# A change to a kernel

A Trainium2 kernel in Tile for eight cores. Each change is traced through the code before it is run; then its result is given, and at the end why.

## The inputs

From the reference program:

~~~python
kernel_name = 'mk_decoder_postln_d1_seqx_r4_5f543e'
~~~

The reference program's inputs, by name, type and shape, before any split over the cores:

~~~text
x: bfloat16 [4, 512, 512]
ctx_2048: bfloat16 [4, 512, 512]
L0_attn_Wq: bfloat16 [512, 512]
L0_attn_Wk: bfloat16 [512, 512]
L0_attn_Wv: bfloat16 [512, 512]
L0_attn_Wp: bfloat16 [512, 512]
L0_xattn_w: bfloat16 [512]
L0_xattn_u: bfloat16 [512]
L0_ffn_gate_w: bfloat16 [1408, 512]
L0_ffn_up_w: bfloat16 [1408, 512]
L0_ffn_down_w: bfloat16 [512, 1408]
L0_ffn_gate_s: bfloat16 [1408]
L0_ffn_up_s: bfloat16 [1408]
L0_ffn_down_s: bfloat16 [512]
~~~

## The kernel

This version passes the check below.

~~~python
import functools
from contextlib import ExitStack
import concourse.bass as bass
import concourse.tile as tile
from concourse import mybir
from concourse.libnrt import (
    TRN2_NUM_CORES_PER_NODE,
    PhysicalAddress,
    get_dma_mask_from_physical,
    logical_to_physical_core_id,
)
F32 = mybir.dt.float32
BF16 = mybir.dt.bfloat16
F16 = mybir.dt.float16
I16 = mybir.dt.int16
ALU = mybir.AluOpType
ACTF = mybir.ActivationFunctionType
AX = mybir.AxisListType
ET = mybir.EngineType
NODE = TRN2_NUM_CORES_PER_NODE
GROUP = [list(range(8))]
H16 = 1536.0
LN127 = 4.844187086458591
SQ32 = 5.656854249492381
EPS = 1e-5
EPSQ = EPS / 127.0
RSCALE = -0.6931471805599453 / 128.0
RBIAS = 0.6931471805599453 * (127.0 - 0.0430)
def input_shard_spec():
    batch = ("core_a", "core_b")
    return {
        "x": (batch, None, None),
        "ctx_2048": (batch, None, "hbm"),
        "L0_xattn_w": ("hbm",),
        "L0_xattn_u": ("hbm",),
        "L0_ffn_gate_w": ("hbm", batch),
        "L0_ffn_up_w": ("hbm", batch),
        "L0_ffn_down_w": (("core_a", "core_b", "hbm"), None),
        "L0_ffn_down_s": (("core_a", "core_b", "hbm"),),
    }
@functools.cache
def core_plan(node_id_4):
    phys_of = [logical_to_physical_core_id(lg, node_id_4, trn_type="TRN2") for lg in range(NODE)]
    progs = {}
    for lg, ps in enumerate(phys_of):
        progs[ps] = (lg % 8, phys_of[lg ^ 1], phys_of[lg - lg % 8])
    return tuple(progs[p] for p in range(NODE))
def engines_for(src, dst, count, taken=0):
    free = get_dma_mask_from_physical(src, dst) & ~taken
    mine = [e for e in range(16) if free >> e & 1][:count]
    assert len(mine) == count
    return sum(1 << e for e in mine)
def kernel(tc, ins, outs):
    nc = tc.nc
    out = outs[0]
    same = core_plan(0) == core_plan(1)
    st = ExitStack()
    sb = st.enter_context(tc.sbuf_pool(name="sb", bufs=1))
    wk = st.enter_context(tc.sbuf_pool(name="wk", bufs=2))
    ps = st.enter_context(tc.psum_pool(name="ps", bufs=1))
    def psml(dt=F32, n=512):
        return ps.tile([128, n], dt, tag="sml", bufs=2, name="psml")
    gT = sb.tile([128, 8, 704], BF16, name="gT")
    uT = sb.tile([128, 8, 704], BF16, name="uT")
    dT = sb.tile([128, 8, 704], BF16, name="dT")
    yall = [sb.tile([128, 2, 256], BF16, name=f"yall{g}") for g in range(2)]
    kbuf = sb.tile([128, 2, 512], F16, name="kbuf")
    yfull = sb.tile([128, 2, 2, 2, 128], BF16, name="yfull")
    fin = [sb.tile([128, 8, 512], BF16, name=f"fin{t}") for t in range(2)]
    cc = st.enter_context(
        tc.collective(
            replica_groups=GROUP,
            shared_outs=[x[:] for x in (gT, uT, dT, *yall, kbuf, yfull, *fin)],
            sems=15,
        )
    )
    early = tc.sbuf_pool(name="early", bufs=1)
    ea = early.__enter__()
    psearly = tc.psum_pool(name="psearly", bufs=1)
    pse = psearly.__enter__()
    def pqk():
        return pse.tile([128, 512], F32, tag="qk", bufs=4, name="pqk")
    def pw(dt=F32, n=512):
        return pse.tile([128, n], dt, tag="w", bufs=2, name="pw")
    xv = ins["x"][0].rearrange("(n p) c -> p n c", p=128)
    xt = ea.tile([128, 4, 512], BF16, name="xt")
    nc.sync.dma_start(out=xt[:, 0:2, :], in_=xv[:, 0:2, :])
    nc.sync.dma_start(out=xt[:, 2:4, :], in_=xv[:, 2:4, :])
    pid = nc.sync.partition_id()
    j = pid % 2
    W = {}
    for nm in ("Wq", "Wk", "Wv"):
        wv = ins["L0_attn_" + nm].rearrange("(n p) c -> p n c", p=128)
        t = ea.tile([128, 4, 512], BF16, name=nm)
        nc.sync.dma_start(out=t[:, 0:2, :], in_=wv[:, bass.ds(j * 2, 2), :])
        nc.sync.dma_start(out=t[:, 2:4, :], in_=wv[:, bass.ds(2 - j * 2, 2), :])
        W[nm] = t
    wp = sb.tile([128, 4, 512], BF16, name="wp")
    nc.sync.dma_start(out=wp[:], in_=ins["L0_attn_Wp"].rearrange("(n p) c -> p n c", p=128))
    W["Wp"] = wp
    gw = ea.tile([128, 2, 6, 128], BF16, name="gw")
    for i, nm in enumerate(("gate", "up")):
        src = ins[f"L0_ffn_{nm}_w"]
        nc.sync.dma_start(out=gw[:, i, 0:5, :], in_=src[0:640, :].rearrange("(n p) c -> p n c", p=128))
        nc.sync.dma_start(out=gw[0:64, i, 5, :], in_=src[640:704, :])
    dw = ea.tile([64, 1408], BF16, name="dw")
    nc.sync.dma_start(out=dw[:], in_=ins["L0_ffn_down_w"][:, :])
    dscol = sb.tile([64, 1], BF16, name="dscol")
    nc.sync.dma_start(out=dscol[:], in_=ins["L0_ffn_down_s"].rearrange("(p o) -> p o", o=1))
    srow = sb.tile([22, 128], BF16, name="srow")
    nc.sync.dma_start(out=srow[0:11, :], in_=ins["L0_ffn_gate_s"].rearrange("(n p) -> n p", p=128))
    nc.sync.dma_start(out=srow[11:22, :], in_=ins["L0_ffn_up_s"].rearrange("(n p) -> n p", p=128))
    wurow = sb.tile([4, 128], BF16, name="wurow")
    nc.sync.dma_start(out=wurow[0:2, :], in_=ins["L0_xattn_w"].rearrange("(n p) -> n p", p=128))
    nc.sync.dma_start(out=wurow[2:4, :], in_=ins["L0_xattn_u"].rearrange("(n p) -> n p", p=128))
    ctxt = ea.tile([128, 4, 256], BF16, name="ctxt")
    nc.sync.dma_start(out=ctxt[:], in_=ins["ctx_2048"][0].rearrange("(n p) c -> p n c", p=128))
    xown = sb.tile([128, 2, 512], BF16, name="xown")
    for t in range(2):
        nc.sync.dma_start(out=xown[:, t : t + 1, :], in_=xv[:, bass.ds(j + 2 * t, 1), :])
    st.enter_context(tc.manual_schedule(engines={ET.PE, ET.Activation, ET.DVE, ET.Pool}))
    def ident(dt, val, name):
        t = sb.tile([128, 128], dt, name=name)
        nc.gpsimd.memset(t[:], 0.0)
        nc.gpsimd.affine_select(
            out=t[:], in_=t[:], pattern=[[-1, 128]], compare_op=ALU.not_equal, fill=val, base=0, channel_multiplier=1
        )
        return t
    onesb = sb.tile([128, 128], BF16, name="onesb")
    nc.gpsimd.memset(onesb[:], 1.0)
    ones512 = ea.tile([128, 512], BF16, name="ones512")
    nc.gpsimd.memset(ones512[:], 1.0)
    idh = ident(F16, 1.0, "idh")
    idb = ident(BF16, 1.0, "idb")
    ones32 = sb.tile([128, 128], F32, name="ones32")
    nc.gpsimd.memset(ones32[:], 1.0)
    onesh = sb.tile([128, 1], F16, name="onesh")
    nc.gpsimd.memset(onesh[:], 1.0)
    cb = sb.tile([128, 3], F32, name="cb")
    for i, v in enumerate((-H16, -0.5, RBIAS)):
        nc.gpsimd.memset(cb[:, i : i + 1], v)
    c_nh, c_mhalf, c_rb = (cb[:, i : i + 1] for i in range(3))
    warm = sb.tile([128, 1], F32, name="warm")
    nc.scalar.activation(warm[:], cb[:, 1:2], ACTF.Exp)
    qk = sb.tile([128, 4, 2, 8, 64], BF16, name="qk")
    nc.gpsimd.memset(qk[:, :, :, :, 32:64], 0.0)
    nc.gpsimd.memset(qk[:, :, 1, :, 32:34], 1.0)
    vaug = sb.tile([128, 4, 8, 33], BF16, name="vaug")
    nc.gpsimd.memset(vaug[:], 0.0)
    neg128 = sb.tile([128, 128], BF16, name="neg128")
    nc.gpsimd.memset(neg128[:], -128.0)
    xs = sb.tile([128, 4], F32, name="xs")
    xa = sb.tile([128, 4], F32, name="xa")
    xq = ea.tile([128, 4, 512], F16, name="xq")
    xT = ea.tile([128, 4, 512], BF16, name="xT")
    def x_scale():
        for h2 in (slice(0, 2), slice(2, 4)):
            nc.vector.tensor_reduce(xs[:, h2], xt[:, h2, :], axis=AX.X, op=ALU.max, apply_absolute_value=True)
        nc.vector.tensor_scalar(xs[:], xs[:], EPS, None, op0=ALU.max)
        nc.vector.reciprocal(xa[:], xs[:])
        nc.vector.tensor_scalar(xa[:], xa[:], 127.0, None, op0=ALU.mult)
        for t in range(4):
            nc.vector.tensor_scalar(xq[:, t, :], xt[:, t, :], xa[:, t : t + 1], H16, op0=ALU.mult, op1=ALU.add)
    def x_transpose(t):
        pt = psml(F16, 512)
        for c in range(4):
            nc.tensor.transpose(pt[:, c * 128 : (c + 1) * 128], xq[:, t, c * 128 : (c + 1) * 128], idh[:])
        nc.scalar.activation(
            xT[:, :, t * 128 : (t + 1) * 128], pt[:].rearrange("p (c k) -> p c k", c=4), ACTF.Identity, bias=c_nh
        )
    wsum = sb.tile([128, 4], F32, name="wsum")
    ws = sb.tile([128, 4], F32, name="ws")
    wrs = sb.tile([128, 4], F32, name="wrs")
    wT = ea.tile([128, 4, 768], BF16, name="wT")
    wpT = sb.tile([128, 4, 512], BF16, name="wpT")
    c3 = [sb.tile([128, 4, 2 - i], F32, name=f"c3{i}") for i in range(2)]
    names = ("Wq", "Wk", "Wv", "Wp")
    tots = {}
    def wsum_act(i):
        scr = ea.tile([128, 2048], BF16, name="scr")
        nc.scalar.activation(
            scr[:], W[names[i]][:].rearrange("p a b -> p (a b)"), ACTF.Abs, accum_out=wsum[:, i : i + 1]
        )
    def wsum_act_end(i):
        p1 = pw()
        nc.tensor.matmul(p1[:, 0:1], lhsT=ones32[:], rhs=wsum[:, i : i + 1], start=True, stop=True)
        tots[i] = p1[:, 0:1]
        if i == 3:
            nc.scalar.copy(wrs[:, 3:4], p1[:, 0:1])
            tots[i] = wrs[:, 3:4]
    def wsum_and(i):
        wabs = ea.tile([128, 2048], BF16, name="wabs")
        flat = W[names[i]][:].rearrange("p a b -> p (a b)")
        nc.vector.tensor_scalar(wabs[:].bitcast(I16), flat.bitcast(I16), 0x7FFF, None, op0=ALU.bitwise_and)
        return wabs
    def wsum_mm(i, wabs):
        p1 = pw()
        for k in range(4):
            nc.tensor.matmul(p1[:], lhsT=onesb[:], rhs=wabs[:, k * 512 : (k + 1) * 512], start=k == 0, stop=k == 3)
        tots[i] = p1
    def wsum_pe_end(i):
        nc.vector.tensor_reduce(wsum[:, i : i + 1], tots[i][:], axis=AX.X, op=ALU.add)
        tots[i] = wsum[:, i : i + 1]
    def ternary(i, ntiles):
        one = slice(i, i + 1)
        nc.vector.tensor_scalar(ws[:, one], tots[i], 1.0 / (512 * 512), EPS, op0=ALU.mult, op1=ALU.max)
        nc.vector.reciprocal(wrs[:, one], ws[:, one])
        if i < 3:
            nc.vector.tensor_scalar(c3[i // 2][:, :, i % 2], xs[:], ws[:, one], 1.0 / 127.0**2, op0=ALU.mult, op1=ALU.mult)
        src = W[names[i]][:, 0:ntiles, :]
        if i == 3:
            ti, tw = src.bitcast(I16), src
        else:
            ti = ea.tile([128, 2, 512], I16, bufs=2, name="wi")[:]
            tw = ea.tile([128, 2, 512], BF16, bufs=2, name="tw")[:]
        nc.vector.tensor_scalar(ti, src, wrs[:, one], 1.0, op0=ALU.mult, op1=ALU.min)
        nc.vector.tensor_scalar(tw, ti, -1.0, None, op0=ALU.max)
        return tw
    def w_transpose(i, tw):
        pt = pw(BF16, 1024)
        pv = pt[:].rearrange("p (c o) -> p c o", c=4)
        for c in range(4):
            for o in range(2):
                nc.tensor.transpose(pv[:, c, o * 128 : (o + 1) * 128], tw[:, o, c * 128 : (c + 1) * 128], idb[:])
        if i == 1:
            nc.scalar.copy(wT[:, 0:2, 256:512], pv[:, 0:2, :])
            return lambda: nc.vector.tensor_copy(wT[:, 2:4, 256:512], pv[:, 2:4, :])
        nc.scalar.copy(wT[:, :, i * 256 : (i + 1) * 256], pv)
    def wp_transpose(tw, cp):
        pt = psml(BF16, 1024)
        pv = pt[:].rearrange("p (c o) -> p c o", c=2)
        for c in range(2):
            for o in range(4):
                cs = slice((2 * cp + c) * 128, (2 * cp + c + 1) * 128)
                nc.tensor.transpose(pv[:, c, o * 128 : (o + 1) * 128], tw[:, o, cs], idb[:])
        nc.vector.tensor_copy(wpT[:, 2 * cp : 2 * cp + 2, :], pv)
    qT = sb.tile([128, 4, 512], BF16, name="qT")
    kT = sb.tile([128, 4, 512], BF16, name="kT")
    pv_of = {}
    def head_scales(m, tp, lo, nw_, tag):
        n = 8 * nw_
        cbc = c3[lo // 2][:, 2 * tp : 2 * tp + 2, :].rearrange("p t w -> p (t w)").unsqueeze(2)
        cbc = cbc.to_broadcast([128, 2 * nw_, 8])
        d, rm, a = (wk.tile([128, 2, n], F32, name=x + tag) for x in ("d", "rm", "a"))
        v = {x: y[:].rearrange("p t (w h) -> p (t w) h", w=nw_) for x, y in (("m", m), ("d", d), ("rm", rm), ("a", a))}
        return a, d, [
            lambda: nc.vector.tensor_tensor(v["d"], v["m"], cbc, op=ALU.mult),
            lambda: nc.vector.tensor_scalar(d[:], d[:], EPSQ, None, op0=ALU.max),
            lambda: nc.vector.reciprocal(rm[:], d[:]),
            lambda: nc.vector.scalar_tensor_tensor(v["a"], v["rm"], 127.0, cbc, op0=ALU.mult, op1=ALU.mult),
        ]
    def qk_mm(t):
        sp = pqk()
        for c in range(4):
            nc.tensor.matmul(
                sp[:], lhsT=xT[:, c, t * 128 : (t + 1) * 128], rhs=wT[:, c, 0:512], start=c == 0, stop=c == 3
            )
        return sp
    def qk_max(m, sp, k):
        nc.vector.tensor_reduce(
            m[:, k, :], sp[:].rearrange("p (h d) -> p h d", d=32), axis=AX.X, op=ALU.max, apply_absolute_value=True
        )
    tis = {}
    def qk_round(t, sp, a):
        tis[t] = ea.tile([128, 16, 32], I16, bufs=4, name="ti")
        nc.vector.tensor_tensor(
            tis[t][:], sp[:].rearrange("p (h d) -> p h d", d=32),
            a[:, t % 2, :].unsqueeze(2).to_broadcast([128, 16, 32]), op=ALU.mult,
        )
    def qk_deq(t, w, d, eng):
        hh = slice(8 * w, 8 * w + 8)
        eng.tensor_tensor(
            qk[:, t, w, :, 0:32], tis[t][:, hh, :], d[:, t % 2, hh].unsqueeze(2).to_broadcast([128, 8, 32]),
            op=ALU.mult,
        )
    def qk_transpose(t, w):
        dst = (qT, kT)[w]
        pt = psml(BF16, 512)
        for hp in range(4):
            nc.tensor.transpose(
                pt[:, hp * 128 : (hp + 1) * 128],
                qk[:, t, w, 2 * hp : 2 * hp + 2, :].rearrange("p h d -> p (h d)"), idb[:],
            )
        nc.scalar.copy(dst[:, :, t * 128 : (t + 1) * 128], pt[:].rearrange("p (i k) -> p i k", i=4))
    vss = [ea.tile([128, 2, 8, 32], F32, name=f"vs{tp}") for tp in range(2)]
    def v_mm(tp):
        sp = pw()
        for t in range(2):
            for c in range(4):
                nc.tensor.matmul(
                    sp[:, t * 256 : (t + 1) * 256], lhsT=xT[:, c, (2 * tp + t) * 128 : (2 * tp + t + 1) * 128],
                    rhs=wT[:, c, 512:768], start=c == 0, stop=c == 3,
                )
        nc.scalar.copy(vss[tp][:].rearrange("p t h d -> p (t h d)"), sp[:])
    def v_quant(tp):
        m = wk.tile([128, 2, 8], F32, name="mv")
        a, d, steps = head_scales(m, tp, 2, 1, "v")
        def finish():
            tv = ea.tile([128, 2, 8, 32], I16, name="tv")
            nc.gpsimd.tensor_tensor(tv[:], vss[tp][:], a[:].unsqueeze(3).to_broadcast([128, 2, 8, 32]), op=ALU.mult)
            nc.gpsimd.tensor_tensor(
                vaug[:, 2 * tp : 2 * tp + 2, :, 0:32], tv[:], d[:].unsqueeze(3).to_broadcast([128, 2, 8, 32]),
                op=ALU.mult,
            )
        return [
            lambda: nc.vector.tensor_reduce(m[:], vss[tp][:], axis=AX.X, op=ALU.max, apply_absolute_value=True),
            *steps, finish,
        ]
    mine = [ea.tile([128, 704], BF16, name=f"mine{i}") for i in range(3)]
    mps = {}
    def ffn_weights(i):
        if i < 2:
            pt = psml(BF16, 1024)
            for n in range(6):
                rows = 128 if n < 5 else 64
                nc.tensor.transpose(pt[:, n * 128 : n * 128 + rows], gw[0:rows, i, n, :], idb[0:rows, 0:rows])
            mps[i] = [(pt, 0, 704)]
        else:
            dscf = sb.tile([64, 1], F32, name="dscf")
            nc.gpsimd.tensor_copy(dscf[:], dscol[:])
            dsdiag = sb.tile([64, 64], BF16, name="dsdiag")
            nc.gpsimd.tensor_tensor(dsdiag[:], idb[0:64, 0:64], dscf[:].to_broadcast([64, 64]), op=ALU.mult)
            mps[i] = []
            for lo, hi in ((0, 6), (6, 11)):
                pt = psml(F32, 512)
                for n in range(lo, hi):
                    nc.tensor.matmul(
                        pt[:, (n - lo) * 64 : (n - lo + 1) * 64], lhsT=dw[:, n * 128 : (n + 1) * 128], rhs=dsdiag[:],
                        start=True, stop=True,
                    )
                mps[i].append((pt, lo * 64, hi * 64))
    def ffn_copy(i):
        for pt, lo, hi in mps[i]:
            nc.scalar.copy(mine[i][:, lo:hi], pt[:, 0 : hi - lo])
    def ffn_bcast(i):
        dst = (gT, uT, dT)[i]
        inc = cc.remote_dma_broadcast_einops(dst[:], mine[i][:], remote_sem=cc.sems[i], repeat="R p f -> S p R f")
        cc.wait_inc(cc.sems[i], inc, acquire=[dst[:]])
    scol = sb.tile([128, 22], F32, name="scol")
    wu = sb.tile([128, 4], F32, name="wu")
    nw = sb.tile([128, 2], F32, name="nw")
    vT = sb.tile([128, 2, 512], BF16, name="vT")
    def small_prep():
        pt = psml(BF16, 1024)
        nc.tensor.transpose(pt[:, 0:22], srow[:], idb[0:22, 0:22])
        nc.tensor.transpose(pt[:, 32:36], wurow[:], idb[0:4, 0:4])
        nc.scalar.copy(scol[:], pt[:, 0:22])
        nc.scalar.copy(wu[:], pt[:, 32:36])
        nc.gpsimd.tensor_scalar(nw[:], wu[:, 0:2], -1.0, 0.0, op0=ALU.mult, op1=ALU.add)
        pt = psml(BF16, 1024)
        for c in range(2):
            for t in range(4):
                nc.tensor.transpose(
                    pt[:, c * 512 + t * 128 : c * 512 + (t + 1) * 128], ctxt[:, t, c * 128 : (c + 1) * 128], idb[:]
                )
        nc.scalar.copy(vT[:].rearrange("p c t -> p (c t)"), pt[:])
    def pmx(dt=F32, n=1024):
        return psl.tile([128, n], dt, tag="mx", bufs=2, name="pmx")
    def pst(dt=F32, n=512):
        return psl.tile([128, n], dt, tag="st", bufs=2, name="pst")
    def arms(engines=(ET.Pool,)):
        for arm in tc.SwitchCoreId(list(engines), n=NODE if same else 4 * NODE):
            yield arm.pa.phys, core_plan(arm.node_id_4 & 1 if not same else 0)[arm.pa.phys]
    def xfer(dst_phys, mask, sem, src, dst):
        pa = PhysicalAddress.from_phys(dst_phys)
        return bass.RemoteDMATransfer(
            dma_engine_mask=mask, srcs=[src], dsts=[bass.Dst(dst, rid=pa.rid, pnc=pa.pnc, write_sem=sem.sem)],
            alu_op=bass.HOSTGEN_ALU_COPY,
        )
    yd = sb.tile([128, 4, 256], BF16, name="yd")
    yT = sb.tile([128, 2, 512], BF16, name="yT")
    qTm = sb.tile([128, 4, 512], BF16, name="qTm")
    hs = (slice(0, 64), slice(64, 128))
    nms = {}
    small = []
    def run_small(n=1):
        for _ in range(min(n, len(small))):
            small.pop(0)()
    sps_of = {}
    def s_mm(i, times=1):
        hp, t = divmod(i, 4)
        sps_of[i] = pmx()
        for i_ in [0, 1] * times:
            nc.tensor.matmul(
                sps_of[i][:, i_ * 512 : (i_ + 1) * 512], lhsT=qT[hs[i_], hp, t * 128 : (t + 1) * 128],
                rhs=kT[hs[i_], hp, :], start=True, stop=True,
            )
    def max_step(i):
        hp, t = divmod(i, 4)
        if t == 0:
            nms[hp] = wk.tile([128, 2, 4], F32, name="nm")
        nc.vector.tensor_reduce(
            nms[hp][:, :, t], sps_of[i][:].rearrange("p (i k) -> p i k", i=2), axis=AX.X, op=ALU.max, negate=True
        )
    def max_end(hp):
        nm = nms[hp]
        mv = qk[:, :, 0, 2 * hp : 2 * hp + 2, :].rearrange("p t i d -> p i t d")
        nc.vector.tensor_scalar(mv[:, :, :, 32], nm[:], LN127 * SQ32, None, op0=ALU.add)
        run_small()
        nc.vector.scalar_tensor_tensor(
            mv[:, :, :, 33], nm[:], LN127 * SQ32, mv[:, :, :, 32], op0=ALU.add, op1=ALU.subtract
        )
        pt = psml(BF16, 512)
        for t in range(4):
            nc.tensor.transpose(
                pt[:, t * 128 : (t + 1) * 128], qk[:, t, 0, 2 * hp : 2 * hp + 2, :].rearrange("p h d -> p (h d)"),
                idb[:],
            )
        nc.scalar.copy(qTm[:, hp, :], pt[:])
    def st_step(hp, kt):
        e = wk.tile([128, 2, 512], F16, tag="e", bufs=8, name="e")
        sps = [pst() for _ in hs]
        for i in range(2):
            nc.tensor.matmul(
                sps[i][:], lhsT=kT[hs[i], hp, kt * 128 : (kt + 1) * 128], rhs=qTm[hs[i], hp, :], start=True, stop=True
            )
        for i in range(2):
            nc.scalar.activation(e[:, i, :], sps[i][:], ACTF.Exp, scale=1.0 / SQ32)
        r = wk.tile([128, 2, 512], BF16, tag="r", bufs=8, name="r")
        eng = nc.vector if hp == 3 else nc.gpsimd
        eng.tensor_scalar(r[:], e[:], 1.0, 128.0, op0=ALU.mult, op1=ALU.add)
        return e, r
    def pv_step(hp, kt, e, r, yp):
        y4 = yp[:, 0:264].rearrange("p (t i e) -> p t i e", t=4, i=2)
        va = vaug[:, kt, 2 * hp : 2 * hp + 2, :].rearrange("p i e -> p (i e)")
        nc.tensor.matmul(
            yp[:, 0:264].rearrange("p (t f) -> p t f", t=4), lhsT=neg128[:],
            rhs=va.unsqueeze(1).to_broadcast([128, 4, 66]), start=kt == 0, stop=False, skip_group_check=True,
        )
        for t in range(4):
            for i in range(2):
                nc.tensor.matmul(
                    y4[:, t, i, :], lhsT=r[:, i, t * 128 : (t + 1) * 128], rhs=vaug[:, kt, 2 * hp + i, :],
                    start=False, stop=False, skip_group_check=True,
                )
                nc.tensor.matmul(
                    y4[:, t, i, 32:33], lhsT=e[:, i, t * 128 : (t + 1) * 128], rhs=onesh[:],
                    start=False, stop=kt == 3, skip_group_check=True,
                )
    def y_end(hp, yp):
        if hp == 3:
            ys = yp[:, 0:264].rearrange("p (a e) -> p a e", e=33)
        else:
            ys = wk.tile([128, 8, 33], F32, name="ys")
            nc.scalar.copy(ys[:].rearrange("p a e -> p (a e)"), yp[:, 0:264])
        m, thr, d, rm, rsum, dd = (wk.tile([128, 8], F32, name="y" + x) for x in ("m", "thr", "d", "rm", "rsum", "dd"))
        eng = nc.vector if hp >= 2 else nc.gpsimd
        def scale():
            yi = wk.tile([128, 8, 32], I16, name="yi")
            eng.tensor_tensor(yi[:], ys[:, :, 0:32], rm[:].unsqueeze(2).to_broadcast([128, 8, 32]), op=ALU.mult)
            eng.tensor_tensor(
                yd[:, :, 64 * hp : 64 * hp + 64].rearrange("p t (i d) -> p t i d", i=2),
                yi[:].rearrange("p (t i) d -> p t i d", i=2),
                dd[:].rearrange("p (t i) -> p t i", i=2).unsqueeze(3).to_broadcast([128, 4, 2, 32]), op=ALU.mult,
            )
        small.extend([
            lambda: nc.vector.tensor_reduce(m[:], ys[:, :, 0:32], axis=AX.X, op=ALU.max, apply_absolute_value=True),
            lambda: nc.vector.tensor_scalar(thr[:], ys[:, :, 32], EPSQ, None, op0=ALU.mult),
            lambda: nc.vector.scalar_tensor_tensor(d[:], m[:], 1.0 / 127.0, thr[:], op0=ALU.mult, op1=ALU.max),
            lambda: nc.vector.reciprocal(rsum[:], ys[:, :, 32]),
            lambda: nc.vector.reciprocal(rm[:], d[:]),
            lambda: (nc.vector.tensor_tensor(dd[:], d[:], rsum[:], op=ALU.mult), scale()),
        ])
    def y_send(g):
        pt = psml(BF16, 512)
        for t in range(4):
            nc.tensor.transpose(pt[:, t * 128 : (t + 1) * 128], yd[:, t, g * 128 : (g + 1) * 128], idb[:])
        (nc.scalar.copy if g else nc.vector.tensor_copy)(
            yT[:, g, :].rearrange("p (o t k) -> p t o k", o=2, t=2), pt[:].rearrange("p (t o k) -> p t o k", o=2, t=2)
        )
        for me, (rank, mate, root) in arms():
            jj = rank % 2
            m1 = engines_for(me, me, 8)
            m2 = engines_for(me, mate, 8, m1)
            cc.remote_dma_fused([
                xfer(me, m1, cc.sems[3 + g], yT[:, g, 256 * jj : 256 * jj + 256], yall[g][:, jj, :]),
                xfer(mate, m2, cc.sems[3 + g], yT[:, g, 256 - 256 * jj : 512 - 256 * jj], yall[g][:, jj, :]),
            ])
        cc.wait_inc(cc.sems[3 + g], 16, acquire=[yall[g][:]])
    def pe_warm(n, rhs, buf=None):
        pt = (buf or pst)()
        for _ in range(n):
            nc.tensor.matmul(pt[:, 0:512], lhsT=idb[:], rhs=rhs, start=True, stop=True)
    def pe_early(n):
        pt = pqk()
        for _ in range(n):
            nc.tensor.matmul(pt[:], lhsT=onesb[:], rhs=ones512[:], start=True, stop=True)
    pe_early(11)
    x_scale()
    wsum_act(0)
    wand = wsum_and(1)
    x_transpose(0)
    x_transpose(1)
    wsum_act_end(0)
    wsum_mm(1, wand)
    x_transpose(2)
    x_transpose(3)
    twq = ternary(0, 2)
    w_transpose(0, twq)
    pe_early(2)
    wsum_pe_end(1)
    twk = ternary(1, 2)
    wand = wsum_and(2)
    half_copy = w_transpose(1, twk)
    half_copy()
    wsum_act(3)
    wsum_mm(2, wand)
    sps = [qk_mm(t) for t in range(2)]
    wsum_pe_end(2)
    twv = ternary(2, 2)
    w_transpose(2, twv)
    sps += [qk_mm(t) for t in range(2, 4)]
    ms = [wk.tile([128, 2, 16], F32, name="mqk") for _ in range(2)]
    h0 = head_scales(ms[0], 0, 0, 2, "qk")
    h1 = head_scales(ms[1], 1, 0, 2, "qk")
    qk_max(ms[0], sps[0], 0)
    qk_max(ms[0], sps[1], 1)
    h0[2][0]()
    qk_max(ms[1], sps[2], 0)
    h0[2][1]()
    h0[2][2]()
    qk_max(ms[1], sps[3], 1)
    h0[2][3]()
    h1[2][0]()
    qk_round(0, sps[0], h0[0])
    h1[2][1]()
    qk_round(1, sps[1], h0[0])
    h1[2][2]()
    qk_deq(0, 1, h0[1], nc.gpsimd)
    qk_deq(1, 1, h0[1], nc.gpsimd)
    qk_deq(0, 0, h0[1], nc.gpsimd)
    h1[2][3]()
    qk_deq(1, 0, h0[1], nc.gpsimd)
    wsum_act_end(3)
    v_mm(0)
    v_mm(1)
    ffn_weights(0)
    ffn_copy(0)
    qk_transpose(0, 1)
    qk_transpose(0, 0)
    qk_transpose(1, 1)
    qk_transpose(1, 0)
    qk_round(2, sps[2], h1[0])
    qk_round(3, sps[3], h1[0])
    psearly.__exit__(None, None, None)
    psl_ctx = tc.psum_pool(name="pslate", bufs=1, reuse_waits="tile")
    psl = psl_ctx.__enter__()
    qk_deq(2, 1, h1[1], nc.gpsimd)
    qk_deq(3, 1, h1[1], nc.vector)
    qk_deq(2, 0, h1[1], nc.gpsimd)
    qk_deq(3, 0, h1[1], nc.gpsimd)
    qk_transpose(2, 1)
    qk_transpose(3, 1)
    vq = [v_quant(tp) for tp in range(2)]
    vq[0].pop(0)()
    vq[1].pop(0)()
    s_mm(0, 2)
    max_step(0)
    s_mm(1, 2)
    qk_transpose(2, 0)
    qk_transpose(3, 0)
    small.extend(f for pair in zip(*vq) for f in pair)
    ffn_weights(1)
    ffn_copy(1)
    run_small(4)
    s_mm(2)
    max_step(1)
    ffn_weights(2)
    ffn_copy(2)
    run_small(4)
    ffn_bcast(0)
    s_mm(3, 2)
    max_step(2)
    run_small(9)
    ffn_bcast(1)
    ffn_bcast(2)
    s_mm(4, 2)
    max_step(3)
    s_mm(5, 2)
    max_end(0)
    pend = []
    yps = {}
    def pv_next():
        h, k, e, r = pend.pop(0)
        if k == 0:
            yps[h] = psml(F32, 512)
        pv_step(h, k, e, r, yps[h])
        if k == 3:
            y_end(h, yps[h])
    for hp in range(4):
        for kt in range(4):
            i = 4 * hp + kt
            er = st_step(hp, kt)
            if i + 6 < 16:
                s_mm(i + 6, 2 if hp == 0 else 1)
            if hp < 3:
                max_step(i + 4)
            run_small(2 if hp < 3 else 9)
            pend.append((hp, kt, *er))
            if len(pend) > 2:
                pv_next()
            if hp == 3:
                run_small(9)
            if hp == 3 and kt < 2:
                wp_transpose(twp, kt)
            if hp == 3 and kt == 1:
                y_send(0)
            if hp == 3:
                pe_warm(1, qT[:, 0, :], pmx)
            if hp == 1 and kt == 2:
                small_prep()
        if hp < 3:
            max_end(hp + 1)
            if hp == 2:
                run_small(9)
                twp = ternary(3, 4)
                pe_warm(4, qT[:, 0, :], pmx)
    while pend:
        pv_next()
    run_small(9)
    pe_warm(1, qT[:, 0, :])
    pps = [pmx()[:, 0:512] for _ in range(2)]
    def wp_mm(g, t):
        for h in range(2):
            nc.tensor.matmul(
                pps[t], lhsT=yall[g][:, h, t * 128 : (t + 1) * 128], rhs=wpT[:, 2 * h + g, :],
                start=(g, h) == (0, 0), stop=(g, h) == (1, 1),
            )
    for t in range(2):
        wp_mm(0, t)
    y_send(1)
    pe_warm(3, wp[:, 0, :])
    for t in range(2):
        wp_mm(1, t)
    early.__exit__(None, None, None)
    la = st.enter_context(tc.sbuf_pool(name="late", bufs=2, reuse_waits="tile"))
    NM = -1.0 / 512
    def ln_stats(z):
        s6, mv = wk.tile([128, 6], F32, name="s6"), wk.tile([128, 2], F32, name="mv2")
        nc.vector.bn_stats(s6[:], z)
        nc.vector.bn_aggr(mv[:], s6[:])
        nc.vector.tensor_scalar(mv[:, 1:2], mv[:, 1:2], EPS, None, op0=ALU.add)
        rstd = wk.tile([128, 1], F32, name="rstd")
        nc.gpsimd.tensor_tensor(rstd[:], mv[:, 1:2], c_mhalf, op=ALU.pow)
        return mv, rstd
    def ln_apply(o, z, st_):
        nc.vector.tensor_scalar(o, z, st_[0][:, 0:1], st_[1][:], op0=ALU.subtract, op1=ALU.mult)
    o = la.tile([128, 2, 513], F16, bufs=1, name="o")
    p = la.tile([128, 2, 513], BF16, bufs=1, name="p")
    q = la.tile([128, 2, 513], F16, bufs=1, name="q")
    nc.gpsimd.memset(o[:, :, 0:1], -30000.0)
    nc.gpsimd.memset(p[:, :, 0:1], 0.0)
    nc.gpsimd.memset(q[:, :, 0:1], 0.0)
    x1 = la.tile([128, 2, 512], F16, bufs=1, name="x1")
    x1T = la.tile([128, 2, 4, 128], F16, bufs=1, name="x1T")
    wpt = wk.tile([128, 1], F32, name="wpt")
    nc.vector.tensor_scalar(wpt[:], wrs[:, 3:4], EPS, None, op0=ALU.mult)
    def attn_scale(t):
        m, a = wk.tile([128, 1], F32, name="pm"), wk.tile([128, 1], F32, name="pa")
        nc.vector.tensor_reduce(m[:], pps[t], axis=AX.X, op=ALU.max, apply_absolute_value=True)
        nc.vector.tensor_scalar(m[:], m[:], wpt[:], 1.0 / 127.0, op0=ALU.max, op1=ALU.mult)
        nc.vector.reciprocal(a[:], m[:])
        u = la.tile([128, 512], I16, name="pu")
        if t == 0:
            nc.vector.tensor_scalar(u[:], pps[t], a[:], None, op0=ALU.mult)
        else:
            nc.scalar.activation(u[:], pps[t], ACTF.Copy, scale=a[:])
        nc.vector.tensor_scalar(m[:], m[:], ws[:, 3:4], None, op0=ALU.mult)
        return u, m
    def ln1_stats(t, u, m):
        z = la.tile([128, 512], F32, name="z")
        nc.vector.scalar_tensor_tensor(z[:], u[:], m[:], xown[:, t, :], op0=ALU.mult, op1=ALU.add)
        return z, ln_stats(z[:])
    z1 = ln1_stats(0, *attn_scale(0))
    um1 = attn_scale(1)
    for t in range(2):
        if t == 1:
            z1 = ln1_stats(1, *um1)
        ts = slice(t * 128, (t + 1) * 128)
        ln_apply(x1[:, t, :], z1[0][:], z1[1])
        pt = psml(F16, 1024)
        for c in range(4):
            nc.tensor.transpose(pt[:, c * 128 : (c + 1) * 128], x1[:, t, c * 128 : (c + 1) * 128], idh[:])
        nc.scalar.copy(x1T[:, t], pt[:, 0:512].rearrange("p (c k) -> p c k", c=4))
        for me, (rank, mate, root) in arms():
            jj = rank % 2
            tr, taken = [], 0
            for dst, ch in ((me, jj), (mate, 1 - jj)):
                for c in range(2):
                    mask = engines_for(me, dst, 4, taken)
                    taken |= mask
                    tr.append(xfer(
                        dst, mask, cc.sems[5 + t], x1T[:, t, 2 * ch + c, :],
                        kbuf[:, c, (2 * t + jj) * 128 : (2 * t + jj + 1) * 128],
                    ))
            cc.remote_dma_fused(tr)
        cc.wait_inc(cc.sems[5 + t], 16, acquire=[kbuf[:, :, t * 256 : (t + 1) * 256]])
    ysc = la.tile([128, 2, 2, 2, 128], BF16, bufs=1, name="ysc")
    den = la.tile([128, 2, 512], BF16, bufs=1, name="den")
    rden = la.tile([128, 2, 512], BF16, bufs=1, name="rden")
    corr = la.tile([128, 2, 512], F16, bufs=1, name="corr")
    num = la.tile([128, 2, 512], BF16, bufs=1, name="num")
    fe, ae, re, fv, ev = (la.tile([128, 2, 512], BF16, bufs=1, name=n) for n in ("fe", "ae", "re", "fv", "ev"))
    def tsl(th, by=0):
        return slice(256 * th + by, 256 * th + 256 + by)
    def scan_from(x, c, th, first):
        return first if th == 0 else x[:, c, 256:257]
    def wkv_o(th, c):
        w_c = wu[:, c : c + 1]
        nc.vector.tensor_tensor_scan(
            o[:, c, tsl(th, 1)], w_c.to_broadcast([128, 256]), kbuf[:, c, tsl(th)], scan_from(o, c, th, -1e38),
            op0=ALU.add, op1=ALU.max,
        )
    def wkv_a(th, c):
        tt = tsl(th)
        u_c, nw_c = wu[:, 2 + c : 3 + c], nw[:, c : c + 1]
        d, f, r, a = (la.tile([128, 256], F16, name=n) for n in ("wd", "wf", "wr", "wa"))
        nc.vector.tensor_tensor(d[:], kbuf[:, c, tt], o[:, c, tt], op=ALU.subtract)
        nc.vector.tensor_scalar(f[:], d[:], nw_c, 0.0, op0=ALU.add, op1=ALU.min)
        nc.vector.tensor_scalar(r[:], d[:], u_c, 40.0, op0=ALU.add, op1=ALU.min)
        nc.scalar.activation(a[:], d[:], ACTF.Relu, bias=nw_c)
        nc.scalar.activation(fe[:, c, tt], f[:], ACTF.Exp)
        nc.scalar.activation(ae[:, c, tt], a[:], ACTF.Exp, scale=-1.0)
        nc.scalar.activation(re[:, c, tt], r[:], ACTF.Exp)
        nc.gpsimd.tensor_tensor(fv[:, c, tt], fe[:, c, tt], vT[:, c, tt], op=ALU.mult)
    def wkv_ev(th):
        tt = tsl(th)
        for c in range(2):
            nc.gpsimd.tensor_tensor(ev[:, c, tt], re[:, c, tt], vT[:, c, tt], op=ALU.mult)
    def wkv_q(th, c):
        tt = tsl(th)
        nc.vector.tensor_tensor_scan(
            q[:, c, tsl(th, 1)], ae[:, c, tt], fe[:, c, tt], scan_from(q, c, th, 0.0), op0=ALU.mult, op1=ALU.add
        )
    def wkv_den(th):
        tt = tsl(th)
        nc.vector.tensor_tensor(den[:, :, tt], re[:, :, tt], q[:, :, tt], op=ALU.add)
        nc.scalar.activation(rden[:, :, tt], den[:].bitcast(I16)[:, :, tt], ACTF.Exp, scale=RSCALE, bias=c_rb)
    def wkv_corr(th):
        tt = tsl(th)
        nc.vector.tensor_tensor(corr[:, :, tt], den[:, :, tt], rden[:, :, tt], op=ALU.mult)
        if th == 0:
            nc.scalar.activation(corr[:, :, tt], corr[:, :, tt], ACTF.Copy, scale=-1.0, bias=2.0)
        else:
            nc.vector.tensor_scalar(corr[:, :, tt], corr[:, :, tt], -1.0, 2.0, op0=ALU.mult, op1=ALU.add)
    def wkv_p(th, c):
        tt = tsl(th)
        nc.vector.tensor_tensor_scan(
            p[:, c, tsl(th, 1)], ae[:, c, tt], fv[:, c, tt], scan_from(p, c, th, 0.0), op0=ALU.mult, op1=ALU.add
        )
    def wkv_num(th):
        tt = tsl(th)
        nc.vector.tensor_tensor(num[:, :, tt], ev[:, :, tt], p[:, :, tt], op=ALU.add)
        nc.vector.tensor_tensor(num[:, :, tt], num[:, :, tt], rden[:, :, tt], op=ALU.mult)
    def wkv_y(th):
        for c in range(2):
            nc.vector.tensor_tensor(
                ysc[:, th, :, c, :], num[:, c, tsl(th)].rearrange("p (o k) -> p o k", o=2),
                corr[:, c, tsl(th)].rearrange("p (o k) -> p o k", o=2), op=ALU.mult,
            )
        for me, (rank, mate, root) in arms():
            jj = rank % 2
            m1 = engines_for(me, me, 8)
            m2 = engines_for(me, mate, 8, m1)
            sem = cc.sems[(7, 12)[th]]
            cc.remote_dma_fused([
                xfer(me, m1, sem, ysc[:, th, jj], yfull[:, th, jj, :, :]),
                xfer(mate, m2, sem, ysc[:, th, 1 - jj], yfull[:, th, jj, :, :]),
            ])
        cc.wait_inc(cc.sems[(7, 12)[th]], 16, acquire=[yfull[:, th]])
    x2 = la.tile([128, 2, 512], F16, bufs=1, name="x2")
    x2T = la.tile([128, 4, 256], F16, bufs=1, name="x2T")
    pts, ln2 = {}, {}
    def x1_back(t):
        pts[t] = psml(F32, 512)
        for c in range(4):
            nc.tensor.matmul(
                pts[t][:, c * 128 : (c + 1) * 128], lhsT=x1T[:, t, c, :], rhs=idh[:], start=c == 0, stop=False,
                skip_group_check=True,
            )
    def y_back(t):
        for c in range(4):
            nc.tensor.matmul(
                pts[t][:, c * 128 : (c + 1) * 128], lhsT=yfull[:, t, c // 2, c % 2, :], rhs=idb[:], start=False,
                stop=c == 3, skip_group_check=True,
            )
    def ln2_stats(t):
        ln2[t] = ln_stats(pts[t][:])
    def ln2_apply(t):
        ln_apply(x2[:, t, :], pts[t][:], ln2[t])
    def x2_transpose(t):
        pt = psml(F16, 1024)
        for c in range(4):
            nc.tensor.transpose(pt[:, c * 128 : (c + 1) * 128], x2[:, t, c * 128 : (c + 1) * 128], idh[:])
        nc.scalar.copy(x2T[:, :, t * 128 : (t + 1) * 128], pt[:, 0:512].rearrange("p (c k) -> p c k", c=4))
    for c in range(2):
        wkv_o(0, c)
        wkv_a(0, c)
    wkv_ev(0)
    wkv_q(0, 0)
    wkv_q(0, 1)
    wkv_den(0)
    wkv_p(0, 0)
    wkv_corr(0)
    wkv_p(0, 1)
    wkv_num(0)
    wkv_y(0)
    wkv_o(1, 0)
    wkv_a(1, 0)
    wkv_o(1, 1)
    x1_back(0)
    pe_warm(8, x1T[:, 0])
    y_back(0)
    pe_warm(8, x1T[:, 0])
    ln2_stats(0)
    wkv_a(1, 1)
    wkv_q(1, 0)
    ln2_apply(0)
    x2_transpose(0)
    wkv_q(1, 1)
    wkv_den(1)
    nc.scalar.activation(warm[:], cb[:, 1:2], ACTF.Silu)
    wkv_ev(1)
    wkv_p(1, 0)
    wkv_p(1, 1)
    wkv_corr(1)
    wkv_num(1)
    wkv_y(1)
    psl_ctx.__exit__(None, None, None)
    psf = st.enter_context(tc.psum_pool(name="psffn", bufs=1, reuse_waits="tile"))
    hdn = la.tile([128, 2, 11, 128], BF16, bufs=1, name="hdn")
    ofin = la.tile([128, 2, 512], BF16, bufs=1, name="ofin")
    gTf = gT[:].rearrange("p r f -> p (r f)")
    uTf = uT[:].rearrange("p r f -> p (r f)")
    dT4 = dT[:].rearrange("p r (n h) -> p n r h", h=64)
    ov = out.rearrange("b (t h p) c -> p b t h c", h=2, t=2)
    pos = {}
    def gate_up(t, n):
        pg = psf.tile([128, 512], F32, tag="g", bufs=5, name="pg")
        for wt, off in ((gTf, 0), (uTf, 128)):
            for c in range(4):
                nc.tensor.matmul(
                    pg[:, off : off + 128], lhsT=wt[:, c * 1408 + n * 128 : c * 1408 + (n + 1) * 128],
                    rhs=x2T[:, c, t * 128 : (t + 1) * 128], start=c == 0, stop=c == 3,
                )
        return pg
    def gated(t, n, pg):
        sg = la.tile([128, 128], F32, name="sg")
        nc.scalar.activation(sg[:], pg[:, 0:128], ACTF.Silu, scale=scol[:, n : n + 1])
        nc.vector.scalar_tensor_tensor(
            hdn[:, t, n, :], pg[:, 128:256], scol[:, 11 + n : 12 + n], sg[:], op0=ALU.mult, op1=ALU.mult
        )
    def down(t, n):
        if n == 0:
            pos[t] = psf.tile([128, 512], F32, tag="pos", bufs=1, name="pos") if t == 0 else psml(F32, 512)
            for c in range(4):
                nc.tensor.matmul(
                    pos[t][:, c * 128 : (c + 1) * 128], lhsT=x2T[:, c, t * 128 : (t + 1) * 128], rhs=idh[:],
                    start=c == 0, stop=False, skip_group_check=True,
                )
        nc.tensor.matmul(
            pos[t][:].rearrange("p (r h) -> p r h", r=8), lhsT=hdn[:, t, n, :], rhs=dT4[:, n],
            start=False, stop=n == 10, skip_group_check=True,
        )
    ends = {}
    def finish(t):
        nh = 1 + t
        w = 512 // nh
        for hh in range(nh):
            cs = slice(hh * w, hh * w + w)
            ln_apply(ofin[:, t, cs], pos[t][:, cs], ends[t])
        for me, (rank, mate, root) in arms((ET.Pool, ET.SP)):
            mask = engines_for(me, root, 8)
            for hh in range(nh):
                cs = slice(hh * w, hh * w + w)
                sem = cc.sems[8 + 2 * t + rank // 4 + 3 * hh]
                cc.remote_dma_fused([xfer(root, mask, sem, ofin[:, t, cs], fin[t][:, rank, cs])])
            for hh in range(nh if rank == 0 else 0):
                cs = slice(hh * w, hh * w + w)
                for half in range(2):
                    h4 = slice(4 * half, 4 * half + 4)
                    cc.wait_inc(cc.sems[8 + 2 * t + half + 3 * hh], 32, acquire=[fin[t][:, h4, cs]])
                    for r in range(4 * half, 4 * half + 4, 2):
                        nc.sync.dma_start(out=ov[:, r // 2, t, :, cs], in_=fin[t][:, r : r + 2, cs])
    gates, downs = [], []
    def ffn_step(lag):
        if len(gates) > lag:
            gated(*gates[0])
            downs.append(gates.pop(0)[0:2])
        if len(downs) > 2:
            down(*downs.pop(0))
    def ffn_gate(t, n):
        gates.append((t, n, gate_up(t, n)))
    for n in range(11):
        ffn_gate(0, n)
        if n >= 2:
            ffn_step(2)
        if n == 5:
            x1_back(1)
            y_back(1)
            ln2_stats(1)
        if n == 7:
            ln2_apply(1)
        if n == 9:
            x2_transpose(1)
    for n in range(11):
        ffn_step(0)
        ffn_gate(1, n)
        if n == 4:
            ends[0] = ln_stats(pos[0][:])
        if n == 6:
            finish(0)
    while gates:
        ffn_step(0)
    while downs:
        down(*downs.pop(0))
    ends[1] = ln_stats(pos[1][:])
    finish(1)
    st.close()
~~~

## The check

Each version is built for the chip and then run in the instruction-level simulator with its race detector on. The run must end, and the outputs must be finite and agree with the reference within bounds. A version can fail by a data race, a semaphore race, a deadlock, NaN or inf, wrong values, a read of memory that it has not written, or a refusal by the build. The simulator fills memory that was never written with NaN and refuses most reads of bytes that still belong to an earlier tile. Tile gives a tile its slot at its first write; tiles of one tag take their slots in the order in which the code first writes them, while other ready work may be reordered; a deadlock over slots is found when the kernel is built. The race detector takes semaphore waits and drains, with what follows from them, as order. Queue order serves between TensorE's matmuls and transposes, except in the row-tile case below; on another engine it does not order a compute instruction's write after an earlier compute instruction's read, whatever the distance. It also counts as data races, when nothing orders them, two engines on one PSUM bank and 32-partition quadrant, reads included; two matmuls from different row tiles of one tiling mode into one bank and quadrant; and two Pool instructions in which different Q7 cores both read or both write the same 16 partitions, the cores being counted from each operand's start partition. A wait on an engine's compute instruction covers its earlier compute instructions. Most reads of SBUF or PSUM bytes last written under another tensor's name are refused, padding included.

## Change 1, to the kernel above

~~~diff
--- before.py
+++ after.py
@@ -227,8 +227,8 @@
             return lambda: nc.vector.tensor_copy(wT[:, 2:4, 256:512], pv[:, 2:4, :])
         nc.scalar.copy(wT[:, :, i * 256 : (i + 1) * 256], pv)
     def wp_transpose(tw, cp):
-        pt = psml(BF16, 1024)
-        pv = pt[:].rearrange("p (c o) -> p c o", c=2)
+        pt = pmx(BF16, 2048)
+        pv = pt[:, 0:1024].rearrange("p (c o) -> p c o", c=2)
         for c in range(2):
             for o in range(4):
                 cs = slice((2 * cp + c) * 128, (2 * cp + c + 1) * 128)
@@ -372,7 +372,7 @@
     qTm = sb.tile([128, 4, 512], BF16, name="qTm")
     hs = (slice(0, 64), slice(64, 128))
     nms = {}
-    small = []
+    small, later = [], []
     def run_small(n=1):
         for _ in range(min(n, len(small))):
             small.pop(0)()
@@ -453,7 +453,7 @@
                 yi[:].rearrange("p (t i) d -> p t i d", i=2),
                 dd[:].rearrange("p (t i) -> p t i", i=2).unsqueeze(3).to_broadcast([128, 4, 2, 32]), op=ALU.mult,
             )
-        small.extend([
+        later.append([
             lambda: nc.vector.tensor_reduce(m[:], ys[:, :, 0:32], axis=AX.X, op=ALU.max, apply_absolute_value=True),
             lambda: nc.vector.tensor_scalar(thr[:], ys[:, :, 32], EPSQ, None, op0=ALU.mult),
             lambda: nc.vector.scalar_tensor_tensor(d[:], m[:], 1.0 / 127.0, thr[:], op0=ALU.mult, op1=ALU.max),
@@ -462,11 +462,11 @@
             lambda: (nc.vector.tensor_tensor(dd[:], d[:], rsum[:], op=ALU.mult), scale()),
         ])
     def y_send(g):
-        pt = psml(BF16, 512)
+        pt = pmx(BF16, 2048)[:, 0:512]
         for t in range(4):
             nc.tensor.transpose(pt[:, t * 128 : (t + 1) * 128], yd[:, t, g * 128 : (g + 1) * 128], idb[:])
         (nc.scalar.copy if g else nc.vector.tensor_copy)(
-            yT[:, g, :].rearrange("p (o t k) -> p t o k", o=2, t=2), pt[:].rearrange("p (t o k) -> p t o k", o=2, t=2)
+            yT[:, g, :].rearrange("p (o t k) -> p t o k", o=2, t=2), pt.rearrange("p (t o k) -> p t o k", o=2, t=2)
         )
         for me, (rank, mate, root) in arms():
             jj = rank % 2
@@ -530,16 +530,12 @@
     qk_deq(1, 1, h0[1], nc.gpsimd)
     qk_deq(0, 0, h0[1], nc.gpsimd)
     h1[2][3]()
-    qk_deq(1, 0, h0[1], nc.gpsimd)
     wsum_act_end(3)
     v_mm(0)
     v_mm(1)
-    ffn_weights(0)
-    ffn_copy(0)
     qk_transpose(0, 1)
+    qk_transpose(1, 1)
     qk_transpose(0, 0)
-    qk_transpose(1, 1)
-    qk_transpose(1, 0)
     qk_round(2, sps[2], h1[0])
     qk_round(3, sps[3], h1[0])
     psearly.__exit__(None, None, None)
@@ -547,6 +543,7 @@
     psl = psl_ctx.__enter__()
     qk_deq(2, 1, h1[1], nc.gpsimd)
     qk_deq(3, 1, h1[1], nc.vector)
+    qk_deq(1, 0, h0[1], nc.gpsimd)
     qk_deq(2, 0, h1[1], nc.gpsimd)
     qk_deq(3, 0, h1[1], nc.gpsimd)
     qk_transpose(2, 1)
@@ -556,26 +553,30 @@
     vq[1].pop(0)()
     s_mm(0, 2)
     max_step(0)
+    qk_transpose(1, 0)
     s_mm(1, 2)
     qk_transpose(2, 0)
     qk_transpose(3, 0)
     small.extend(f for pair in zip(*vq) for f in pair)
+    ffn_weights(0)
+    ffn_copy(0)
+    run_small(4)
+    s_mm(2)
+    max_step(1)
     ffn_weights(1)
     ffn_copy(1)
     run_small(4)
-    s_mm(2)
-    max_step(1)
-    ffn_weights(2)
-    ffn_copy(2)
-    run_small(4)
-    ffn_bcast(0)
     s_mm(3, 2)
     max_step(2)
     run_small(9)
+    ffn_weights(2)
+    ffn_copy(2)
+    ffn_bcast(0)
     ffn_bcast(1)
     ffn_bcast(2)
     s_mm(4, 2)
     max_step(3)
+    small_prep()
     s_mm(5, 2)
     max_end(0)
     pend = []
@@ -595,28 +596,30 @@
                 s_mm(i + 6, 2 if hp == 0 else 1)
             if hp < 3:
                 max_step(i + 4)
+            while later and (hp == 3 or len(later) > 1):
+                small.extend(later.pop(0) or [])
             run_small(2 if hp < 3 else 9)
+            if hp < 3 and later and i % 4 == 2:
+                small.extend(later.pop(0))
             pend.append((hp, kt, *er))
             if len(pend) > 2:
                 pv_next()
             if hp == 3:
+                while later:
+                    small.extend(later.pop(0))
                 run_small(9)
             if hp == 3 and kt < 2:
                 wp_transpose(twp, kt)
             if hp == 3 and kt == 1:
                 y_send(0)
-            if hp == 3:
-                pe_warm(1, qT[:, 0, :], pmx)
-            if hp == 1 and kt == 2:
-                small_prep()
         if hp < 3:
             max_end(hp + 1)
             if hp == 2:
                 run_small(9)
                 twp = ternary(3, 4)
-                pe_warm(4, qT[:, 0, :], pmx)
     while pend:
         pv_next()
+    small.extend(later.pop(0))
     run_small(9)
     pe_warm(1, qT[:, 0, :])
     pps = [pmx()[:, 0:512] for _ in range(2)]
~~~

### Trace

1. The hunks, in order.
 - `wp_transpose`: its tile moves from `psml(BF16, 1024)` (tag `sml`) to `pmx(BF16, 2048)` (tag `mx`, pool `pslate`), using columns 0:1024.
 - `small, later = [], []`: a new Python list.
 - `y_end`: its six closures go into `later` as one list, no longer straight into `small`.
 - `y_send`: its tile moves from `sml` to `mx`, columns 0:512, and `pt[:]` becomes `pt`.
 - `qk_deq(1, 0)` and `qk_transpose(1, 0)` move later, `qk_transpose(1, 1)` moves ahead of `(0, 0)`, and `ffn_weights(0)`/`ffn_copy(0)` move past `s_mm(1, 2)`.
 - `ffn_weights(1)`, `ffn_weights(2)`, their copies and `ffn_bcast(0)` move; `small_prep()` moves from hp 1, kt 2 to before `s_mm(5, 2)`.
 - Main loop: `later` is drained at certain trips, and the `pe_warm(..., pmx)` calls are gone.
 - After the loop: `small.extend(later.pop(0))`.

2. Shapes and banks. `mx` tiles were [128, 1024] F32, 4096 B per partition. [128, 2048] BF16 is also 4096 B, so the tag does not grow. PSUM in the late phase is `sml` 2 banks, `mx` 2 × 2 banks and `st` 2 banks, 8 in all. The used 1024 BF16 columns are 2048 B, one bank. `pmx` reads `psl` when called, and both `wp_transpose` and `y_send` are called after `psl = psl_ctx.__enter__()`. The build has no space fault here.

3. The slice forms. `pmx(BF16, 2048)[:, 0:512]` is already an access pattern, and `pt[:, t * 128 : (t + 1) * 128]` and `pt.rearrange(...)` are applied to it. The passing `pps` uses the same kind of slice as an operand. The transposes are BF16 into BF16, aligned runs of 128 elements, so the paired-word rule for 2-byte transposes is met.

4. `later`: does any `pop(0)` meet an empty list? `pv_next` runs at trip i on entry i−2. `y_end(0)` (entry 3) comes at i=5; `later` has one entry. At i=6 the test `len(later) > 1` is false, and `i % 4 == 2` moves the entry into `small` after `run_small(2)`. `y_end(1)` (entry 7) comes at i=9 and is moved at i=10. `y_end(2)` (entry 11) comes at i=13, and the inner `while later` moves it; `run_small(9)` follows. After the loop, entries 14 and 15 are left; `while pend` calls `y_end(3)`, so `later` has one entry for the final pop. No IndexError.

5. Is `yd` complete for `y_send(0)` at i=13? It transposes columns 0:128, written by hp 0 and hp 1. The hp 0 closures start at i=7, two a trip, plus one in `max_end(2)` after i=7, so they end by i=9 (2+1+2+1). The hp 1 closures enter at i=10: two run at i=11, one in `max_end(3)`, and the rest in `run_small(9)` before `ternary(3, 4)`. Both groups are written before i=13. Group 1 needs hp 2 (run at i=13) and hp 3 (run by the last `run_small(9)`). This closes.

6. The moved q transpose. `qk_deq(1, 0)` reads `tis[1]`, one of four `ti` buffers, and `h0[1]`, one of two `dqk` buffers with only two tiles of that tag. `qk_transpose(1, 0)` is written after `max_step(0)` and before `s_mm(1, 2)`, the first reader of `qT[..., 128:256]`. `s_mm(0)` reads query tile 0 and all four key tiles, which are transposed earlier. `max_end(0)` writes columns 32 and 33 of `qk` later. No missing write.

7. The `sml` tag after the moves. `ffn_weights(2)` takes two `sml` tiles, and `ffn_copy(2)` empties both before the next user. `small_prep` takes two, each copied out before `max_end(0)`. No `yps` tile is alive yet, since the first is made in the loop. The bcasts use `cc.sems[0..2]` in the same order. `small_prep` reads `ctxt` and the row tiles loaded by DMA at the start, and outside `small_prep` its `vT` and `wu` are used only in the later stage. This closes.

8. The `mx` slots in the loop, two of them. `s_mm(15)` is issued at i=9 and `max_step(15)` at i=11, so all score tiles are released by then. At i=12 `wp_transpose(twp, 0)` takes one slot, and its `nc.vector.tensor_copy(wpT...)` frees it. At i=13 `wp_transpose(twp, 1)` takes another, freed the same way. `y_send(0)` takes the third tile, which waits only for the first copy, already in the vector queue ahead. It is freed by the `yT` copy. No hold here.

9. The `mx` slots after the loop. `pps = [pmx()[:, 0:512] for _ in range(2)]` makes two tiles; their slots come at the first write. The next lines are:
 `for t in range(2): wp_mm(0, t)`
 `y_send(1)`
 `wp_mm(0, 0)` writes `pps[0]` and `wp_mm(0, 1)` writes `pps[1]`. With `bufs=2` both `mx` slots are now taken.

10. When do those slots come free? The remaining accessors of `pps[t]` are `wp_mm(1, t)`, with `stop=(g, h) == (1, 1)`, and `attn_scale(t)`, whose `tensor_reduce` and rounding read `pps[t]`. All are written after `y_send(1)`.

11. What does `y_send(1)` need? `pt = pmx(BF16, 2048)[:, 0:512]` is the third `mx` tile alive, so its first transpose must wait for one of the two slots. In the passing version this was a `psml` tile, outside that tag. Could the scheduler avoid the wait by moving `wp_mm(1, t)` ahead? PE is under `tc.manual_schedule`, and in any case `wp_mm(1, t)` reads `yall[1]`, which the `remote_dma_fused` inside `y_send(1)` fills and `cc.wait_inc(cc.sems[4], 16, acquire=[yall[g][:]])` hands over. That transfer reads `yT[:, 1]`, copied from this very `pt`. Could `pt` take its slot before `pps`? Tiles of one tag are first written in code order, and `wp_mm(0, t)` comes first.

12. The cycle is therefore: transposes of `y_send(1)` → a free `mx` slot → last reads of `pps[0]` or `pps[1]` in `attn_scale` → `wp_mm(1, t)` → `yall[1]` → the transfer of `yT[:, 1]` → the transposes of `y_send(1)`. It holds on every schedule, as it runs through data as well as slots.

13. The other places. `pe_warm(3, wp[:, 0, :])` uses `pst`, and the removed `pe_warm` calls had no reader. The removal of those calls leaves only timing behind.

14. Weighing. Steps 2 to 8 show no refusal, unwritten read or lost order. The fault of step 12 is certain: three live tiles on a two-slot tag, the third needed to finish the first two. A slot cycle is found when the kernel is built, before anything runs. The forecast is a deadlock at the `mx` tile of `y_send(1)`.

Verdict before the run: it deadlocks (chance of passing: 2 in 100).

### Result

The version deadlocked.

~~~text
concourse.bass_interp.DeadlockException: Deadlock detected!
Tile pmx_1705 (needed by I-1706, InstMatmult from kernel.py::467) is waiting for a slot of tag 'mx' of pool 'pslate' (bufs=2); all of that tag's slots are held by pmx_1699, pmx_1700.
If the tiles on a line above must be live at the same time, raise bufs= for their tag or give some of them another tag.
Core 0, ins I-1707, InstMatmult from kernel.py::467 deadlocked waiting for instruction I-1706, InstMatmult from kernel.py::467 to start in instruction I-1707
Core 0, ins I-1708, InstMatmult from kernel.py::467 deadlocked waiting for instruction I-1707, InstMatmult from kernel.py::467 to start in instruction I-1708
Core 0, ins I-1710, InstTensorCopy from kernel.py::468 deadlocked waiting for instruction I-1706, InstMatmult from kernel.py::467 to complete in instruction I-1710
Core 0, ins I-1710, InstTensorCopy from kernel.py::468 deadlocked waiting for instruction I-1708, InstMatmult from kernel.py::467 to complete in instruction I-1710
Core 0, ins I-1710, InstTensorCopy from kernel.py::468 deadlocked waiting for instruction I-1709, InstMatmult 
~~~

## Trying a fix

Step 12 found it: `pmx_1705` is the `mx` tile of `y_send(1)`, `pmx_1699` and `pmx_1700` are the two `pps`, and I-1706 at line 467 is its first transpose. Only this call meets live `pps`, so only it leaves `mx`; `y_send(0)` stays.

~~~diff
--- before.py
+++ after.py
@@ -463,5 +463,5 @@
         ])
     def y_send(g):
-        pt = pmx(BF16, 2048)[:, 0:512]
+        pt = (psml(BF16, 512) if g else pmx(BF16, 2048))[:, 0:512]
         for t in range(4):
             nc.tensor.transpose(pt[:, t * 128 : (t + 1) * 128], yd[:, t, g * 128 : (g + 1) * 128], idb[:])
~~~

At `y_send(1)` the two `sml` slots last held `yps[2]`, emptied by a copy into `ys`, and `yps[3]`, whose readers all precede the call. One is therefore free without `pps`. The [128, 512] BF16 tile fits one bank, so PSUM stays at 8 banks. `y_send(0)` runs before `pps` exists. The remaining risk is a race or wrong value among the moved lines, which the build stop hid; the recount shows none. Chance of passing: 90 in 100.

The patched version was refused by the build.

~~~text
(TensorTensor: I-380)Source Kernel "test_kernel:timed_kernel"File "kernel.py",line 272 [INTERNAL_ERROR] [NCC_IBIR766] Instruction I-380 (TensorTensor) cannot run on engine Pool: the Pool engine does not support a mixed int/float TensorTensor (in0=int16, in1=float32). This is an instruction-specific engine requirement. Please check if the opcode is allowed to run on this engine with this exact instruction configuration. - Please open a support ticket at https:/issues/new. You may also be able to obtain more information using the 'XLA_IR_DEBUG' and 'XLA_HLO_DEBUG' environment variables.
~~~

### A second try, on top of the first

The first fault is gone: no slot message remains, and a later build fault that it hid now shows. I-380 at line 272 is the `eng.tensor_tensor(` of `qk_deq`, which multiplies the I16 tile `tis[t]` (in0=int16) by the F32 tile `d` (in1=float32). Six of the seven calls pass `nc.gpsimd`, so the Pool engine gets a mixed product. Change 1 only moved one such call; the operand types stand in the kernel above too. The same slip is in `finish` (`tv` by `d`) and in `scale` (`yi` by `dd`) for hp 0 and 1. One repair is to keep the I16 rounding but take these products off Pool. The vector engine already runs both forms. The rounding before each goes along, so no I16 tile is left to Pool.

~~~diff
--- before.py
+++ after.py
@@ -270,5 +270,5 @@
     def qk_deq(t, w, d, eng):
         hh = slice(8 * w, 8 * w + 8)
-        eng.tensor_tensor(
+        nc.vector.tensor_tensor(
             qk[:, t, w, :, 0:32], tis[t][:, hh, :], d[:, t % 2, hh].unsqueeze(2).to_broadcast([128, 8, 32]),
             op=ALU.mult,
@@ -298,6 +298,6 @@
         def finish():
             tv = ea.tile([128, 2, 8, 32], I16, name="tv")
-            nc.gpsimd.tensor_tensor(tv[:], vss[tp][:], a[:].unsqueeze(3).to_broadcast([128, 2, 8, 32]), op=ALU.mult)
-            nc.gpsimd.tensor_tensor(
+            nc.vector.tensor_tensor(tv[:], vss[tp][:], a[:].unsqueeze(3).to_broadcast([128, 2, 8, 32]), op=ALU.mult)
+            nc.vector.tensor_tensor(
                 vaug[:, 2 * tp : 2 * tp + 2, :, 0:32], tv[:], d[:].unsqueeze(3).to_broadcast([128, 2, 8, 32]),
                 op=ALU.mult,
@@ -445,5 +445,5 @@
             nc.scalar.copy(ys[:].rearrange("p a e -> p (a e)"), yp[:, 0:264])
         m, thr, d, rm, rsum, dd = (wk.tile([128, 8], F32, name="y" + x) for x in ("m", "thr", "d", "rm", "rsum", "dd"))
-        eng = nc.vector if hp >= 2 else nc.gpsimd
+        eng = nc.vector
         def scale():
             yi = wk.tile([128, 8, 32], I16, name="yi")
~~~

No TensorTensor with an I16 operand remains on Pool: `qk_deq`, `finish` and `scale` all run on the vector engine, which already takes these types in `qk_deq(3, 1)` and for hp 2 and 3. Tiles, shapes and code order stay, so slots and space are unchanged, and each product follows its inputs in the vector queue. The risk is a further refusal behind this one, or a race or value fault among the moved lines. Chance of passing: 80 in 100.

The patched version passed the check.

The run confirms that both build stops are gone; it passed the check and was not run on a chip. Slot cycle and mixed products are cured. "Six of the seven calls" is false: seven of eight pass `nc.gpsimd`. "Each product follows its inputs in the vector queue" is not true of `vss[tp]` and of `ys` for hp 0 and 1: the scalar engine writes them, and their readers on the vector engine wait for that. Given up are these products' place on Pool and `mx` for `y_send(1)`. Whether the two rounding products had to move was not tested alone.

## Why change 1 failed

The first message states the rule: a tile waits while all slots of its tag are held. Before change 1, `y_send` took `psml(BF16, 512)`, a separate tag whose release does not depend on `yall[1]`. The `cc.wait_inc` line itself executes nothing and holds no engine; the later read of `yall[1]` in `wp_mm(1, t)` waits for the count.

The second rule comes from the build, as its message puts it for I-380: the Pool engine does not support a mixed int/float TensorTensor, here with in0=int16 and in1=float32. A float product that only writes an I16 tile is not what that message names. Nothing printed protected these lines before the change: the first kernel, which is given as passing, has the same operand types on Pool. The messages do not show why it was accepted, and the move of `qk_deq(1, 0)` changes no type.

The trace in hindsight. The forecast was right about the deadlock. Steps 9 to 12 decided it. Recounting steps 4 and 5 gives the same trips: `y_end(0)` at i=5, `y_end(1)` at i=9 and `y_end(2)` at i=13, with hp 0 closures finished by i=9. Step 8's `s_mm(15)` at i=9 and `max_step(15)` at i=11 also hold. The result agrees with step 11, that the slots are taken by `pps` first. Step 14's finding of no refusal in steps 2 to 8 did not cover engine and operand types, where the next build stopped. The failing version's run tested neither the values nor the order of the other moved lines; the patched version's pass did, with the engine of five product lines changed as well: one in `qk_deq`, two in `finish` and two in `scale`.

To carry over. When a PSUM tile moves to another tag, count the tiles of that tag still live at its first write. If they hold all of its slots, check that at least one is released without data that the new tile itself produces, and without an instruction written behind the new tile's first write on an engine under `tc.manual_schedule`; here both needed such data, through a transfer to another buffer. Check also the input types of each instruction against its engine, in unchanged lines too.
